# A change to a kernel

A Trainium2 kernel in Tile for eight cores. Each change is traced through the code before it is run; then its result is given, and at the end why.

## The inputs

From the reference program:

~~~python
kernel_name = 'mk_flamingo_gated_d1_seqx_r2_1efce2'
~~~

The reference program's inputs, by name, type and shape, before any split over the cores:

~~~text
x: bfloat16 [16, 100, 512]
ctx_1024: bfloat16 [16, 722, 512]
g_xattn: bfloat16 [1]
g_ffn: bfloat16 [1]
L0_xattn_w_sim: bfloat16 [1536]
L0_xattn_b_sim: bfloat16 [1]
L0_xattn_W_qv: bfloat16 [2048, 512]
L0_xattn_b_qv: bfloat16 [512]
L0_ffn_q_w: bfloat16 [512, 512]
L0_ffn_q_b: bfloat16 [512]
L0_ffn_k_w: bfloat16 [512, 256]
L0_ffn_k_b: bfloat16 [256]
L0_ffn_v_w: bfloat16 [512, 256]
L0_ffn_v_b: bfloat16 [256]
L0_ffn_o_w: bfloat16 [512, 512]
L0_ffn_o_b: bfloat16 [512]
L0_ffn_router_w: bfloat16 [512, 8]
L0_ffn_router_b: bfloat16 [8]
L0_ffn_w1: bfloat16 [8, 512, 1024]
L0_ffn_b1: bfloat16 [8, 1024]
L0_ffn_w2: bfloat16 [8, 1024, 512]
L0_ffn_b2: bfloat16 [8, 512]
~~~

## The kernel

This version passes the check below.

~~~python
import concourse.bass as bass
import concourse.tile as tile
from concourse import mybir
from concourse.kernels.custom_comms.mesh import tile_mesh_allgather_device
BF = mybir.dt.bfloat16
F32 = mybir.dt.float32
AF = mybir.ActivationFunctionType
ALU = mybir.AluOpType
AX = mybir.AxisListType
CORES = ("core_a", "core_b", "hbm")
T = 100
L = 722
NE = 8
def input_shard_spec():
    return {"x": (CORES, None, None), "ctx_1024": (CORES, None, None)}
def kernel(tc, ins, outs):
    nc = tc.nc
    out = outs[0]
    V, S, G, P = nc.vector, nc.scalar, nc.gpsimd, nc.tensor
    with tc.sbuf_pool(name="sb", bufs=1) as sb, tc.psum_pool(name="ps", bufs=1) as psp:
        def t(name, shape, dt=BF):
            return sb.tile(shape, dt, name=name)
        def bank(name, shape, dt=F32, tag="w", bufs=4):
            return psp.tile(shape, dt, name=name, tag=tag, bufs=bufs)
        def row2(ap):
            return ap.rearrange("(o c) -> o c", o=1)
        x_sb = t("x_sb", [T, 2, 512])
        nc.sync.dma_start(out=x_sb[:], in_=ins["x"].rearrange("b t d -> t b d"))
        NR = 12 + 4 + 64
        rows = t("rows", [NR, 128])
        S.dma_start(out=rows[0:12, :], in_=ins["L0_xattn_w_sim"].rearrange("(r c) -> r c", c=128))
        ctx_sb = []
        for b in range(2):
            c = t(f"ctx{b}", [128, 6, 512])
            nc.sync.dma_start(
                out=c[:, 0:5, :],
                in_=ins["ctx_1024"][b, 0:640, :].rearrange("(p t) d -> p t d", t=5),
            )
            nc.sync.dma_start(out=c[0:82, 5, :], in_=ins["ctx_1024"][b, 640:722, :])
            ctx_sb.append(c)
        wqv = sb.tile([128, 16, 512], BF, name="wqv", tag="big")
        for i in (0, 1, 2, 3):
            nc.sync.dma_start(
                out=wqv[:, 4 * i:4 * i + 4, :],
                in_=ins["L0_xattn_W_qv"][512 * i:512 * i + 512, :].rearrange("(k p) n -> p k n", p=128),
            )
        qw = t("qw", [128, 4, 512])
        nc.sync.dma_start(out=qw[:], in_=ins["L0_ffn_q_w"].rearrange("(k p) n -> p k n", p=128))
        kwc = t("kwc", [128, 4, 256])
        nc.sync.dma_start(out=kwc[:], in_=ins["L0_ffn_k_w"].rearrange("(k p) n -> p k n", p=128))
        vw = t("vw", [128, 4, 256])
        nc.sync.dma_start(out=vw[:], in_=ins["L0_ffn_v_w"].rearrange("(k p) n -> p k n", p=128))
        ow = t("ow", [128, 2, 512])
        nc.sync.dma_start(out=ow[:], in_=ins["L0_ffn_o_w"][0:256, :].rearrange("(k p) n -> p k n", p=128))
        w1s, w2s = [], []
        for e in range(NE):
            w1 = sb.tile([128, 4, 1024], BF, name=f"w1_{e}", tag="w1", bufs=5)
            nc.sync.dma_start(out=w1[:], in_=ins["L0_ffn_w1"][e].rearrange("(k p) n -> p k n", p=128))
            w2 = sb.tile([128, 8, 512], BF, name=f"w2_{e}", tag="w2", bufs=5)
            nc.sync.dma_start(out=w2[:], in_=ins["L0_ffn_w2"][e].rearrange("(k p) n -> p k n", p=128))
            w1s.append(w1)
            w2s.append(w2)
        ident = t("ident", [128, 128])
        identf = t("identf", [128, 128], F32)
        ones = t("ones", [128, 512])
        V.memset(ones[:], 1.0)
        V.memset(ident[:], 0.0)
        G.affine_select(out=ident[:], in_=ident[:], compare_op=ALU.not_equal, fill=1.0, base=0,
                        pattern=[[-1, 128]], channel_multiplier=1)
        V.memset(identf[:], 0.0)
        G.affine_select(out=identf[:], in_=identf[:], compare_op=ALU.not_equal, fill=1.0, base=0,
                        pattern=[[-1, 128]], channel_multiplier=1)
        mhalf = t("mhalf", [128, 2], F32)
        V.memset(mhalf[:], -0.5)
        BQ, QBO, KBO, VBO, RBO, GO, LW = 0, 512, 1024, 1536, 1792, 1800, 1804
        line = t("line", [128, LW])
        V.memset(line[:], 0.0)
        G.dma_start(out=line[0:1, GO:GO + 1], in_=row2(ins["g_xattn"]))
        G.dma_start(out=line[0:1, GO + 1:GO + 2], in_=row2(ins["g_ffn"]))
        G.dma_start(out=line[0:1, GO + 2:GO + 3], in_=row2(ins["L0_xattn_b_sim"]))
        G.dma_start(out=line[0:1, BQ:BQ + 512], in_=row2(ins["L0_xattn_b_qv"]))
        for u in range(2):
            G.dma_start(out=line[0:1, QBO:QBO + 512].rearrange("o (h u c) -> o h u c", u=2, c=16)[:, :, u, :],
                        in_=ins["L0_ffn_q_b"].rearrange("(o h c) -> o h c", o=1, c=32)[:, :, 0:16])
            G.dma_start(out=line[0:1, KBO:KBO + 512].rearrange("o (h u c) -> o h u c", u=2, c=16)[:, :, u, :],
                        in_=ins["L0_ffn_k_b"].rearrange("(o h c) -> o h c", o=1, c=16))
        G.dma_start(out=line[0:1, VBO:VBO + 256], in_=row2(ins["L0_ffn_v_b"]))
        G.dma_start(out=line[0:1, RBO:RBO + 8], in_=row2(ins["L0_ffn_router_b"]))
        rw = t("rw", [128, 4, 8])
        G.dma_start(out=rw[:], in_=ins["L0_ffn_router_w"].rearrange("(k p) n -> p k n", p=128))
        rows2 = t("rows2", [68, 128])
        G.dma_start(out=rows2[0:4, :], in_=ins["L0_ffn_o_b"].rearrange("(r c) -> r c", c=128))
        G.dma_start(out=rows2[4:68, :], in_=ins["L0_ffn_b1"].rearrange("e (r c) -> (e r) c", c=128))
        b2_sb = t("b2_sb", [8, 512])
        G.dma_start(out=b2_sb[:], in_=ins["L0_ffn_b2"][:, :])
        vaug = []
        for b in range(2):
            va = t(f"vaug{b}", [T, 16, 17])
            G.memset(va[:], 1.0)
            vaug.append(va)
        lom = t("lom", [128, 1], F32)
        pid_i = t("pid_i", [128, 1], mybir.dt.int32)
        G.iota(pid_i[:], pattern=[[0, 1]], base=0, channel_multiplier=1)
        V.tensor_scalar(out=pid_i[:], in0=pid_i[:], scalar1=4, scalar2=1, op0=ALU.logical_shift_right, op1=ALU.bitwise_and)
        V.tensor_copy(out=lom[:], in_=pid_i[:])
        V.tensor_scalar(out=lom[:], in0=lom[:], scalar1=-1.0, scalar2=None, op0=ALU.mult)
        def junk(n):
            for _ in range(n):
                pj = bank("junk", [128, 512], tag="w", bufs=4)
                P.matmul(pj[:], lhsT=ones[:, 0:128], rhs=ones[:, 0:512], start=True, stop=True)
        W2C, W3C = 4, 8
        OB, B1 = 0, 4
        cols = t("cols", [128, 12], F32)
        colsb = t("colsb", [128, 4])
        cols2 = t("cols2", [128, 68], F32)
        tg = t("tg", [128, 4], F32)
        def ln_stats(src, nm, nb):
            st = t(f"st_{nm}", [T, nb, 6], F32)
            mv = t(f"mv_{nm}", [T, nb, 2], F32)
            for b in range(nb):
                V.bn_stats(out=st[:, b, :], in_=src[b])
            for b in range(nb):
                V.bn_aggr(out=mv[:, b, :], in_=st[:, b, :])
            rs = t(f"rs_{nm}", [T, nb], F32)
            V.tensor_scalar(out=rs[:], in0=mv[:, :, 1], scalar1=1e-5, scalar2=None, op0=ALU.add)
            G.tensor_tensor(out=rs[:], in0=rs[:], in1=mhalf[0:T, 0:nb], op=ALU.pow)
            return mv, rs
        encT = t("encT", [128, 4, 2, T])
        encS = t("encS", [128, 4, 2, T])
        hqT = t("hqT", [128, 4, 2, T])
        ehqT = t("ehqT", [128, 4, 2, T])
        ehcT = t("ehcT", [128, 4, 2, T])
        hsT = t("hsT", [128, 4, 2, T])
        enc = t("enc", [T, 2, 512])
        ctxT = [t(f"ctxT{b}", [128, 4, L]) for b in range(2)]
        m2 = t("m2", [T, 2], F32)
        sims, E, En, ET = [None] * 2, [None] * 2, [None] * 2, [None] * 2
        def ctx_group(b, q):
            wdt = 256 if q < 2 else 210
            pc = bank(f"ctxp{b}_{q}", [128, 4, 256], BF)
            for tt in (2 * q, 2 * q + 1):
                n = 128 if tt < 5 else 82
                o = (tt % 2) * 128
                for k in range(4):
                    P.transpose(pc[:, k, o:o + n], ctx_sb[b][0:n, tt, k * 128:(k + 1) * 128], ident[0:n, 0:n])
            if (q + b) % 2 == 0:
                V.tensor_copy(out=ctxT[b][:, :, q * 256:q * 256 + wdt], in_=pc[:, :, 0:wdt])
            else:
                S.copy(out=ctxT[b][:, :, q * 256:q * 256 + wdt], in_=pc[:, :, 0:wdt])
        def sim_mm(b):
            sims[b] = bank(f"sim{b}", [T, 2, 512], tag="d", bufs=2)
            for h in range(2):
                for k in range(4):
                    P.matmul(sims[b][:, h, 0:361], lhsT=encS[:, k, b, :], rhs=ctxT[b][:, k, h * 361:(h + 1) * 361], start=k == 0, stop=k == 3)
        def sim_soft(b):
            nm = t(f"nm{b}", [T, 1], F32)
            V.tensor_reduce(out=nm[:], in_=sims[b][:, :, 0:361], axis=AX.XY, op=ALU.max, negate=True)
            G.tensor_scalar(out=m2[:, b:b + 1], in0=nm[:], scalar1=-1.0, scalar2=None, op0=ALU.mult)
            E[b] = t(f"E{b}", [T, L])
            rsum = t(f"rsum{b}", [T, 1], F32)
            S.activation(out=E[b][:].rearrange("p (h c) -> p h c", h=2), in_=sims[b][:, :, 0:361], func=AF.Exp, bias=nm[:], accum_out=rsum[:])
            rinv = t(f"rinv{b}", [T, 1], F32)
            V.reciprocal(out=rinv[:], in_=rsum[:])
            En[b] = t(f"En{b}", [T, L])
            V.tensor_scalar(out=En[b][:], in0=E[b][:], scalar1=rinv[:], scalar2=None, op0=ALU.mult)
        def et_mm(b):
            pe = bank(f"ETp{b}", [128, 6, T], BF)
            for tt in range(6):
                n = 128 if tt < 5 else 82
                P.transpose(pe[0:n, tt, :], En[b][:, tt * 128:tt * 128 + n], ident[0:T, 0:T])
            ET[b] = t(f"ET{b}", [128, 6, T])
            V.tensor_copy(out=ET[b][:, 0:3, :], in_=pe[:, 0:3, :])
            S.copy(out=ET[b][:, 3:5, :], in_=pe[:, 3:5, :])
            S.copy(out=ET[b][0:82, 5, :], in_=pe[0:82, 5, :])
        def hq_mm(b):
            ph = bank(f"hqp{b}", [128, 4, T])
            for k in range(4):
                for tt in range(6):
                    n = 128 if tt < 5 else 82
                    P.matmul(ph[:, k, :], lhsT=ctx_sb[b][0:n, tt, k * 128:(k + 1) * 128], rhs=ET[b][0:n, tt, :], start=tt == 0, stop=tt == 5)
            S.copy(out=hqT[:, :, b, :], in_=ph[:])
            V.tensor_tensor(out=ehqT[:, :, b, :], in0=ph[:], in1=encT[:, :, b, :], op=ALU.mult)
        ys = [None] * 2
        def y_part(b, part, kidx, start, stop):
            for k in range(4):
                P.matmul(ys[b][:], lhsT=part[:, k, b, :], rhs=wqv[:, kidx + k, :], start=False, stop=stop and k == 3)
        x2s, bases = [None] * 2, [None] * 2
        def x2_ln(b):
            x2 = t(f"x2_{b}", [T, 512], F32)
            V.scalar_tensor_tensor(out=x2[:], in0=ys[b][:], scalar=tg[0:T, 0:1], in1=x_sb[:, b, :], op0=ALU.mult, op1=ALU.add)
            mv, rs = ln_stats([x2[:]], f"y{b}", 1)
            hs = t(f"hs{b}", [T, 512])
            V.tensor_scalar(out=hs[:], in0=x2[:], scalar1=mv[:, 0, 0:1], scalar2=rs[:, 0:1], op0=ALU.subtract, op1=ALU.mult)
            x2s[b] = (x2, mv, rs)
            return hs
        def base_ops(b):
            x2, mv, rs = x2s[b]
            ab = t(f"ab{b}", [T, 2], F32)
            G.tensor_tensor(out=ab[:, 1:2], in0=rs[:], in1=tg[0:T, 1:2], op=ALU.mult)
            G.tensor_scalar(out=ab[:, 0:1], in0=ab[:, 1:2], scalar1=1.0, scalar2=None, op0=ALU.add)
            G.tensor_tensor(out=ab[:, 1:2], in0=ab[:, 1:2], in1=mv[:, 0, 0:1], op=ALU.mult)
            base = t(f"base{b}", [T, 512], F32)
            G.tensor_scalar(out=base[:], in0=x2[:], scalar1=ab[:, 0:1], scalar2=ab[:, 1:2], op0=ALU.mult, op1=ALU.subtract)
            bases[b] = base
        def hs_tr(b, hs):
            pt = bank(f"hsp{b}", [128, 4, T], BF)
            for k in range(4):
                P.transpose(pt[:, k, :], hs[:, k * 128:(k + 1) * 128], ident[0:T, 0:T])
            S.copy(out=hsT[:, 0:2, b, :], in_=pt[:, 0:2, :])
            V.tensor_copy(out=hsT[:, 2:4, b, :], in_=pt[:, 2:4, :])
        with tc.manual_schedule(engines={mybir.EngineType.PE}):
            junk(9)
            mv, rs = ln_stats([x_sb[:, 0, :], x_sb[:, 1, :]], "x", 2)
            for b in range(2):
                V.tensor_scalar(out=enc[:, b, :], in0=x_sb[:, b, :], scalar1=mv[:, b, 0:1], scalar2=rs[:, b:b + 1], op0=ALU.subtract, op1=ALU.mult)
            colp = bank("colp", [128, 12], BF)
            P.transpose(colp[:], rows[0:12, :], ident[0:12, 0:12])
            V.tensor_copy(out=cols[:], in_=colp[:])
            V.tensor_copy(out=colsb[:], in_=colp[:, 0:4])
            junk(4)
            pt = bank("encp", [128, 4, 2, T], BF)
            for b in range(2):
                for k in range(4):
                    P.transpose(pt[:, k, b, :], enc[:, b, k * 128:(k + 1) * 128], ident[0:T, 0:T])
            for k in range(4):
                if k < 2:
                    V.tensor_scalar(out=encS[:, k], in0=pt[:, k], scalar1=cols[:, W3C + k:W3C + k + 1],
                                    scalar2=cols[:, W2C + k:W2C + k + 1], op0=ALU.mult, op1=ALU.add)
                else:
                    S.activation(out=encS[:, k], in_=pt[:, k], func=AF.Identity, scale=cols[:, W3C + k:W3C + k + 1],
                                 bias=cols[:, W2C + k:W2C + k + 1])
            S.copy(out=encT[:], in_=pt[:])
            for q in range(3):
                ctx_group(0, q)
            sim_mm(0)
            sim_soft(0)
            for q in range(3):
                ctx_group(1, q)
            sim_mm(1)
            sim_soft(1)
            et_mm(0)
            colp2 = bank("colp2", [128, 68], BF)
            P.transpose(colp2[:], rows2[:], ident[0:68, 0:68])
            gp = bank("gp", [128, 3])
            P.matmul(gp[:], lhsT=ones[:, 0:128], rhs=line[:, GO:GO + 3], start=True, stop=True)
            pr = bank("rt", [T, 2])
            for b in range(2):
                for k in range(4):
                    P.matmul(pr[:, b:b + 1], lhsT=encT[:, k, b, :], rhs=colsb[:, k:k + 1], start=k == 0, stop=k == 3)
            S.activation(out=tg[:, 0:2], in_=gp[:, 0:2], func=AF.Tanh)
            V.tensor_copy(out=tg[:, 2:3], in_=gp[:, 2:3])
            V.tensor_scalar(out=tg[:, 3:4], in0=tg[:, 1:2], scalar1=0.3, scalar2=None, op0=ALU.mult)
            V.tensor_copy(out=cols2[:], in_=colp2[:])
            hq_mm(0)
            et_mm(1)
            r = t("r", [T, 2], F32)
            V.scalar_tensor_tensor(out=r[:], in0=m2[:], scalar=tg[0:T, 2:3], in1=pr[:], op0=ALU.add, op1=ALU.add)
            rb = t("rb", [T, 2, 128], F32)
            V.tensor_copy(out=rb[:], in_=r[:].unsqueeze(2).to_broadcast([T, 2, 128]))
            prow = bank("rrow", [128, 2, T])
            for b in range(2):
                P.matmul(prow[:, b, :], lhsT=rb[:, b, :], rhs=identf[0:T, 0:T], start=True, stop=True)
            nR = t("nR", [128, 2], F32)
            V.tensor_reduce(out=nR[:], in_=prow[:], axis=AX.X, op=ALU.max, negate=True)
            hq_mm(1)
            ecol = t("ecol", [T, 2])
            for b in range(2):
                S.activation(out=ecol[:, b:b + 1], in_=r[:, b:b + 1], func=AF.Exp, bias=nR[0:T, b:b + 1])
            phc = bank("hcp", [128, 2, 5])
            for b in range(2):
                for k in range(4):
                    P.matmul(phc[:, b, k:k + 1], lhsT=enc[:, b, k * 128:(k + 1) * 128], rhs=ecol[:, b:b + 1], start=True, stop=True)
                P.matmul(phc[:, b, 4:5], lhsT=ones[0:T, 0:128], rhs=ecol[:, b:b + 1], start=True, stop=True)
            rS = t("rS", [128, 2], F32)
            V.reciprocal(out=rS[:], in_=phc[:, :, 4])
            hc = t("hc", [128, 2, 4], F32)
            V.tensor_tensor(out=hc[:], in0=phc[:, :, 0:4], in1=rS[:].unsqueeze(2).to_broadcast([128, 2, 4]), op=ALU.mult)
            for b in range(2):
                V.tensor_tensor(out=ehcT[:, :, b, :], in0=encT[:, :, b, :], in1=hc[:, b, :].unsqueeze(2).to_broadcast([128, 4, T]), op=ALU.mult)
            for b in range(2):
                ys[b] = bank(f"y{b}", [T, 512], tag="d", bufs=2)
                P.matmul(ys[b][:], lhsT=ones[:, 0:T], rhs=line[:, BQ:BQ + 512], start=True, stop=False)
                y_part(b, encT, 0, True, False)
                y_part(b, hqT, 4, False, False)
                y_part(b, ehqT, 8, False, False)
                y_part(b, ehcT, 12, False, True)
            hss = [x2_ln(b) for b in range(2)]
            for b in range(2):
                base_ops(b)
            qd = t("qd", [128, 4, 16, 2, 16])
            kd = t("kd", [128, 4, 16, 2, 16])
            for u in range(2):
                G.tensor_copy(out=qd[:, :, :, u, :], in_=qw[:].rearrange("p k (h c) -> p k h c", c=32)[:, :, :, 0:16])
                G.tensor_copy(out=kd[:, :, :, u, :], in_=kwc[:].rearrange("p k (h c) -> p k h c", c=16))
            QT = t("QT", [128, 4, 2, T])
            KT = t("KT", [128, 4, 2, T])
            aoT = t("aoT", [128, 2, 2, T])
            for b in range(2):
                hs_tr(b, hss[b])
            for b in range(2):
                pq = bank(f"pq{b}", [128, 4, T])
                pk = bank(f"pk{b}", [128, 4, T])
                for tt in range(4):
                    c = slice(tt * 128, (tt + 1) * 128)
                    P.matmul(pq[:, tt], lhsT=line[:, QBO + tt * 128:QBO + (tt + 1) * 128], rhs=ones[:, 0:T], start=True, stop=False)
                    for k in range(4):
                        P.matmul(pq[:, tt], lhsT=qd[:, k, 4 * tt:4 * tt + 4].rearrange("p h u c -> p (h u c)"), rhs=hsT[:, k, b, :], start=False, stop=k == 3)
                for tt in range(4):
                    P.matmul(pk[:, tt], lhsT=line[:, KBO + tt * 128:KBO + (tt + 1) * 128], rhs=ones[:, 0:T], start=True, stop=False)
                    for k in range(4):
                        P.matmul(pk[:, tt], lhsT=kd[:, k, 4 * tt:4 * tt + 4].rearrange("p h u c -> p (h u c)"), rhs=hsT[:, k, b, :], start=False, stop=k == 3)
                qhi = t(f"qhi{b}", [128, 4, T])
                S.copy(out=qhi[:], in_=pq[:])
                V.scalar_tensor_tensor(out=QT[:, :, b, :], in0=qhi[:], scalar=lom[:], in1=pq[:], op0=ALU.mult, op1=ALU.add)
                S.copy(out=KT[:, :, b, :], in_=pk[:])
            nm16 = [t(f"nm16_{b}", [T, 4, 4]) for b in range(2)]
            def s_mm(b):
                for g in range(2):
                    psn = bank(f"S{b}{g}", [T, 2, 512], tag="d", bufs=2)
                    for a2 in range(2):
                        a = 2 * g + a2
                        for tt in range(4):
                            P.matmul(psn[:, a2, tt * T:(tt + 1) * T], lhsT=QT[32 * a:32 * a + 32, tt, b, :], rhs=KT[32 * a:32 * a + 32, tt, b, :], start=True, stop=True)
                    V.tensor_reduce(out=nm16[b][:, 2 * g:2 * g + 2, :], in_=psn[:, :, 0:400].rearrange("p a (q s) -> p a q s", q=4), axis=AX.X, op=ALU.max, negate=True)
            psts = [[None] * 4 for _ in range(2)]
            def st_mm(b):
                for a in range(4):
                    pst = bank(f"ST{b}{a}", [T, 4, T])
                    psts[b][a] = pst
                    for tt in range(4):
                        P.matmul(pst[:, tt, :], lhsT=KT[32 * a:32 * a + 32, tt, b, :], rhs=QT[32 * a:32 * a + 32, tt, b, :], start=tt == 0, stop=False, skip_group_check=True)
            EA = [[None] * 4 for _ in range(2)]
            def mx_mm(b):
                for a in range(4):
                    pst = psts[b][a]
                    for tt in range(4):
                        P.matmul(pst[:, tt, :], lhsT=nm16[b][:, a, tt:tt + 1].to_broadcast([T, T]), rhs=ident[0:T, 0:T], start=False, stop=tt == 3, skip_group_check=True)
                    EA[b][a] = t(f"EA{b}{a}", [T, 4, T])
                    S.activation(out=EA[b][a][:], in_=pst[:], func=AF.Exp, scale=0.25)
            def v_mm(b):
                pv = bank(f"pv{b}", [T, 256])
                P.matmul(pv[:], lhsT=ones[:, 0:T], rhs=line[:, VBO:VBO + 256], start=True, stop=False)
                for k in range(4):
                    P.matmul(pv[:], lhsT=hsT[:, k, b, :], rhs=vw[:, k, :], start=False, stop=k == 3)
                V.tensor_copy(out=vaug[b][:, :, 0:16], in_=pv[:].rearrange("p (h c) -> p h c", c=16))
            def av_mm(b):
                pao = bank(f"ao{b}", [T, 16, 17])
                for a in range(4):
                    for tt in range(4):
                        h = 4 * tt + a
                        P.matmul(pao[:, h, :], lhsT=EA[b][a][:, tt, :], rhs=vaug[b][:, h, :], start=True, stop=True)
                rec = t(f"rec{b}", [T, 16], F32)
                V.reciprocal(out=rec[:], in_=pao[:, :, 16])
                aon = t(f"aon{b}", [T, 256])
                V.tensor_tensor(out=aon[:].rearrange("p (h c) -> p h c", c=16), in0=pao[:, :, 0:16], in1=rec[:].unsqueeze(2).to_broadcast([T, 16, 16]), op=ALU.mult)
                return aon
            def ao_tr(b, aon):
                pa = bank(f"aoTp{b}", [128, 2, T], BF)
                for k in range(2):
                    P.transpose(pa[:, k, :], aon[:, k * 128:(k + 1) * 128], ident[0:T, 0:T])
                V.tensor_copy(out=aoT[:, :, b, :], in_=pa[:])
            s_mm(0)
            v_mm(0)
            v_mm(1)
            s_mm(1)
            st_mm(0)
            mx_mm(0)
            st_mm(1)
            mx_mm(1)
            aon0 = av_mm(0)
            aon1 = av_mm(1)
            ao_tr(0, aon0)
            ao_tr(1, aon1)
            mT = t("mT", [128, 4, 2, T])
            for th in range(2):
                pm = bank(f"pm{th}", [128, 2, 2, T])
                for u in range(2):
                    tt = 2 * th + u
                    for k in range(2):
                        P.matmul(pm[:, u], lhsT=ow[:, k, tt * 128:(tt + 1) * 128], rhs=aoT[:, k], start=k == 0, stop=k == 1)
                    if u == 0:
                        S.activation(out=mT[:, tt], in_=pm[:, u], func=AF.Identity, bias=cols2[:, OB + tt:OB + tt + 1])
                    else:
                        V.tensor_scalar(out=mT[:, tt], in0=pm[:, u], scalar1=cols2[:, OB + tt:OB + tt + 1], scalar2=None, op0=ALU.add)
            pl = bank("pl", [T, 2, 8])
            for b in range(2):
                P.matmul(pl[:, b, :], lhsT=ones[:, 0:T], rhs=line[:, RBO:RBO + 8], start=True, stop=False)
                for k in range(4):
                    P.matmul(pl[:, b, :], lhsT=mT[:, k, b, :], rhs=rw[:, k, :], start=False, stop=k == 3)
            top = t("top", [T, 2, 8], F32)
            ex = t("ex", [T, 2, 8], F32)
            zs = t("zs", [T, 2], F32)
            nmx = t("nmx", [T, 2], F32)
            V.tensor_reduce(out=nmx[:], in_=pl[:], axis=AX.X, op=ALU.max, negate=True)
            for b in range(2):
                S.activation(out=ex[:, b, :], in_=pl[:, b, :], func=AF.Exp, bias=nmx[:, b:b + 1], accum_out=zs[:, b:b + 1])
            for b in range(2):
                V.max(out=top[:, b, :], in_=pl[:, b, :])
            pr_ = t("prb", [T, 2, 8], F32)
            sm = t("sm", [T, 2], F32)
            for b in range(2):
                V.scalar_tensor_tensor(out=pr_[:, b, :], in0=pl[:, b, :], scalar=top[:, b, 1:2], in1=ex[:, b, :], op0=ALU.is_ge, op1=ALU.mult, accum_out=sm[:, b:b + 1])
            V.scalar_tensor_tensor(out=sm[:], in0=zs[:], scalar=1e-8, in1=sm[:], op0=ALU.mult, op1=ALU.add)
            V.reciprocal(out=sm[:], in_=sm[:])
            comb = t("comb", [T, 2, 8])
            V.tensor_tensor(out=comb[:], in0=pr_[:], in1=sm[:].unsqueeze(2).to_broadcast([T, 2, 8]), op=ALU.mult)
            cb = t("cb", [128, 8, 2, T])
            combT = t("combT", [8, 2, T])
            def cb_mm(es):
                for b in range(2):
                    pcb = bank(f"pcb{b}{es[0]}", [128, 4, T])
                    for u, e in enumerate(es):
                        P.matmul(pcb[:, u, :], lhsT=comb[:, b, e:e + 1].to_broadcast([T, 128]), rhs=ident[0:T, 0:T], start=True, stop=True)
                    V.tensor_copy(out=cb[:, es[0]:es[0] + 4, b, :], in_=pcb[:])
            acc = bank("acc", [128, 2, 512], tag="d", bufs=2)
            pend = []
            first = [True] * 4
            def second(e, f, hw, last):
                for dt_ in range(4):
                    P.matmul(acc[:, dt_ // 2, (dt_ % 2) * 200:(dt_ % 2) * 200 + 200], lhsT=w2s[e][:, f, dt_ * 128:(dt_ + 1) * 128], rhs=hw, start=first[dt_] and dt_ % 2 == 0, stop=last, skip_group_check=True)
                    first[dt_] = False
            def h1_mm(e, f):
                p1 = bank(f"h{e}_{f}", [128, 2 * T])
                for k in range(4):
                    P.matmul(p1[:], lhsT=w1s[e][:, k, f * 128:(f + 1) * 128], rhs=mT[:, k], start=k == 0, stop=k == 3)
                g1 = sb.tile([128, 2 * T], BF, name=f"g{e}_{f}", tag="g1", bufs=5)
                S.activation(out=g1[:], in_=p1[:], func=AF.Gelu, bias=cols2[:, B1 + e * 8 + f:B1 + e * 8 + f + 1])
                return g1
            def hw_op(e, f, g1):
                hw = sb.tile([128, 2 * T], BF, name=f"hw{e}_{f}", tag="hw", bufs=5)
                V.tensor_tensor(out=hw[:], in0=g1[:], in1=cb[:, e].rearrange("p b t -> p (b t)"), op=ALU.mult)
                pend.append((e, f, hw[:]))
            pre = [h1_mm(0, f) for f in range(3)]
            cb_mm((0, 1, 2, 3))
            for f in range(3):
                hw_op(0, f, pre[f])
            for e in range(NE):
                for f in range(8):
                    if e == 0 and f < 3:
                        continue
                    hw_op(e, f, h1_mm(e, f))
                    second(*pend.pop(0), False)
                    if e == 0 and f == 5:
                        cb_mm((4, 5, 6, 7))
                        pct = bank("pct", [8, 2, T], BF)
                        for b in range(2):
                            P.transpose(pct[:, b, :], comb[:, b, :], ident[0:T, 0:T])
                        V.tensor_copy(out=combT[:], in_=pct[:])
                    if e == 1 and f == 0:
                        for dt_ in range(4):
                            P.matmul(acc[:, dt_ // 2, (dt_ % 2) * 200:(dt_ % 2) * 200 + 200], lhsT=b2_sb[:, dt_ * 128:(dt_ + 1) * 128], rhs=combT[:], start=False, stop=False, skip_group_check=True)
            while pend:
                it = pend.pop(0)
                second(*it, not pend)
        moT = t("moT", [128, 4, 2, T])
        V.tensor_copy(out=moT[:, 0:2].rearrange("p a b t -> p (a b t)"), in_=acc[:, 0, 0:400])
        S.copy(out=moT[:, 2:4].rearrange("p a b t -> p (a b t)"), in_=acc[:, 1, 0:400])
        mine = t("mine", [T, 2, 512])
        for b in range(2):
            po = bank(f"po{b}", [T, 512], BF)
            for k in range(4):
                P.transpose(po[:, k * 128:(k + 1) * 128], moT[:, k, b, :], ident[:])
            V.scalar_tensor_tensor(out=mine[:, b, :], in0=po[:], scalar=tg[0:T, 3:4], in1=bases[b][:], op0=ALU.mult, op1=ALU.add)
        every = sb.tile([T, 8, 2, 512], BF, name="every", tag="big")
        tile_mesh_allgather_device(
            tc, every[:].rearrange("p r b d -> p r (b d)"), mine[:].rearrange("p b d -> p (b d)"),
            "R p f -> S p R f", replica_groups=[list(range(8))],
        )
        nc.sync.dma_start(out=out.rearrange("(r b) t d -> t r b d", r=8), in_=every[:])
~~~

## The check

Each version is built for the chip and then run in the instruction-level simulator with its race detector on. The run must end, and the outputs must be finite and agree with the reference within bounds. A version can fail by a data race, a semaphore race, a deadlock, NaN or inf, wrong values, a read of memory that it has not written, or a refusal by the build. The simulator fills memory that was never written with NaN and refuses most reads of bytes that still belong to an earlier tile. Tile gives a tile its slot at its first write; tiles of one tag take their slots in the order in which the code first writes them, while other ready work may be reordered; a deadlock over slots is found when the kernel is built. The race detector takes semaphore waits and drains, with what follows from them, as order. Queue order serves between TensorE's matmuls and transposes, except in the row-tile case below; on another engine it does not order a compute instruction's write after an earlier compute instruction's read, whatever the distance. It also counts as data races, when nothing orders them, two engines on one PSUM bank and 32-partition quadrant, reads included; two matmuls from different row tiles of one tiling mode into one bank and quadrant; and two Pool instructions in which different Q7 cores both read or both write the same 16 partitions, the cores being counted from each operand's start partition. A wait on an engine's compute instruction covers its earlier compute instructions. Most reads of SBUF or PSUM bytes last written under another tensor's name are refused, padding included.

## Change 1, to the kernel above

~~~diff
--- before.py
+++ after.py
@@ -24,6 +24,9 @@
             return psp.tile(shape, dt, name=name, tag=tag, bufs=bufs)
         def row2(ap):
             return ap.rearrange("(o c) -> o c", o=1)
+        BQ, QBO, KBO, VBO, RBO, GO, LW = 0, 512, 1024, 1536, 1792, 1800, 1804
+        line = t("line", [128, LW])
+        V.memset(line[:], 0.0)
         x_sb = t("x_sb", [T, 2, 512])
         nc.sync.dma_start(out=x_sb[:], in_=ins["x"].rearrange("b t d -> t b d"))
         NR = 12 + 4 + 64
@@ -52,6 +55,15 @@
         nc.sync.dma_start(out=vw[:], in_=ins["L0_ffn_v_w"].rearrange("(k p) n -> p k n", p=128))
         ow = t("ow", [128, 2, 512])
         nc.sync.dma_start(out=ow[:], in_=ins["L0_ffn_o_w"][0:256, :].rearrange("(k p) n -> p k n", p=128))
+        rw = t("rw", [128, 4, 8])
+        nc.sync.dma_start(out=rw[:], in_=ins["L0_ffn_router_w"].rearrange("(k p) n -> p k n", p=128))
+        nc.sync.dma_start(out=line[0:1, VBO:VBO + 256], in_=row2(ins["L0_ffn_v_b"]))
+        nc.sync.dma_start(out=line[0:1, RBO:RBO + 8], in_=row2(ins["L0_ffn_router_b"]))
+        rows2 = t("rows2", [68, 128])
+        nc.sync.dma_start(out=rows2[0:4, :], in_=ins["L0_ffn_o_b"].rearrange("(r c) -> r c", c=128))
+        nc.sync.dma_start(out=rows2[4:68, :], in_=ins["L0_ffn_b1"].rearrange("e (r c) -> (e r) c", c=128))
+        b2_sb = t("b2_sb", [8, 512])
+        nc.sync.dma_start(out=b2_sb[:], in_=ins["L0_ffn_b2"][:, :])
         w1s, w2s = [], []
         for e in range(NE):
             w1 = sb.tile([128, 4, 1024], BF, name=f"w1_{e}", tag="w1", bufs=5)
@@ -70,29 +82,19 @@
         V.memset(identf[:], 0.0)
         G.affine_select(out=identf[:], in_=identf[:], compare_op=ALU.not_equal, fill=1.0, base=0,
                         pattern=[[-1, 128]], channel_multiplier=1)
+        econst = t("econst", [128, 16], F32)
+        V.memset(econst[:], 2.718281828459045)
         mhalf = t("mhalf", [128, 2], F32)
         V.memset(mhalf[:], -0.5)
-        BQ, QBO, KBO, VBO, RBO, GO, LW = 0, 512, 1024, 1536, 1792, 1800, 1804
-        line = t("line", [128, LW])
-        V.memset(line[:], 0.0)
-        G.dma_start(out=line[0:1, GO:GO + 1], in_=row2(ins["g_xattn"]))
-        G.dma_start(out=line[0:1, GO + 1:GO + 2], in_=row2(ins["g_ffn"]))
-        G.dma_start(out=line[0:1, GO + 2:GO + 3], in_=row2(ins["L0_xattn_b_sim"]))
-        G.dma_start(out=line[0:1, BQ:BQ + 512], in_=row2(ins["L0_xattn_b_qv"]))
         for u in range(2):
             G.dma_start(out=line[0:1, QBO:QBO + 512].rearrange("o (h u c) -> o h u c", u=2, c=16)[:, :, u, :],
                         in_=ins["L0_ffn_q_b"].rearrange("(o h c) -> o h c", o=1, c=32)[:, :, 0:16])
             G.dma_start(out=line[0:1, KBO:KBO + 512].rearrange("o (h u c) -> o h u c", u=2, c=16)[:, :, u, :],
                         in_=ins["L0_ffn_k_b"].rearrange("(o h c) -> o h c", o=1, c=16))
-        G.dma_start(out=line[0:1, VBO:VBO + 256], in_=row2(ins["L0_ffn_v_b"]))
-        G.dma_start(out=line[0:1, RBO:RBO + 8], in_=row2(ins["L0_ffn_router_b"]))
-        rw = t("rw", [128, 4, 8])
-        G.dma_start(out=rw[:], in_=ins["L0_ffn_router_w"].rearrange("(k p) n -> p k n", p=128))
-        rows2 = t("rows2", [68, 128])
-        G.dma_start(out=rows2[0:4, :], in_=ins["L0_ffn_o_b"].rearrange("(r c) -> r c", c=128))
-        G.dma_start(out=rows2[4:68, :], in_=ins["L0_ffn_b1"].rearrange("e (r c) -> (e r) c", c=128))
-        b2_sb = t("b2_sb", [8, 512])
-        G.dma_start(out=b2_sb[:], in_=ins["L0_ffn_b2"][:, :])
+        G.dma_start(out=line[0:1, GO:GO + 1], in_=row2(ins["g_xattn"]))
+        G.dma_start(out=line[0:1, GO + 1:GO + 2], in_=row2(ins["g_ffn"]))
+        G.dma_start(out=line[0:1, GO + 2:GO + 3], in_=row2(ins["L0_xattn_b_sim"]))
+        G.dma_start(out=line[0:1, BQ:BQ + 512], in_=row2(ins["L0_xattn_b_qv"]))
         vaug = []
         for b in range(2):
             va = t(f"vaug{b}", [T, 16, 17])
@@ -184,6 +186,14 @@
         def y_part(b, part, kidx, start, stop):
             for k in range(4):
                 P.matmul(ys[b][:], lhsT=part[:, k, b, :], rhs=wqv[:, kidx + k, :], start=False, stop=stop and k == 3)
+        def y_begin(b):
+            ys[b] = bank(f"y{b}", [T, 512], tag="d", bufs=2)
+            P.matmul(ys[b][:], lhsT=ones[:, 0:T], rhs=line[:, BQ:BQ + 512], start=True, stop=False)
+            y_part(b, encT, 0, True, False)
+        def y_end(b):
+            y_part(b, hqT, 4, False, False)
+            y_part(b, ehqT, 8, False, False)
+            y_part(b, ehcT, 12, False, True)
         x2s, bases = [None] * 2, [None] * 2
         def x2_ln(b):
             x2 = t(f"x2_{b}", [T, 512], F32)
@@ -208,7 +218,7 @@
                 P.transpose(pt[:, k, :], hs[:, k * 128:(k + 1) * 128], ident[0:T, 0:T])
             S.copy(out=hsT[:, 0:2, b, :], in_=pt[:, 0:2, :])
             V.tensor_copy(out=hsT[:, 2:4, b, :], in_=pt[:, 2:4, :])
-        with tc.manual_schedule(engines={mybir.EngineType.PE}):
+        with tc.manual_schedule(engines={mybir.EngineType.PE, mybir.EngineType.Pool}):
             junk(9)
             mv, rs = ln_stats([x_sb[:, 0, :], x_sb[:, 1, :]], "x", 2)
             for b in range(2):
@@ -238,7 +248,6 @@
                 ctx_group(1, q)
             sim_mm(1)
             sim_soft(1)
-            et_mm(0)
             colp2 = bank("colp2", [128, 68], BF)
             P.transpose(colp2[:], rows2[:], ident[0:68, 0:68])
             gp = bank("gp", [128, 3])
@@ -250,8 +259,10 @@
             S.activation(out=tg[:, 0:2], in_=gp[:, 0:2], func=AF.Tanh)
             V.tensor_copy(out=tg[:, 2:3], in_=gp[:, 2:3])
             V.tensor_scalar(out=tg[:, 3:4], in0=tg[:, 1:2], scalar1=0.3, scalar2=None, op0=ALU.mult)
-            V.tensor_copy(out=cols2[:], in_=colp2[:])
+            y_begin(0)
+            et_mm(0)
             hq_mm(0)
+            y_begin(1)
             et_mm(1)
             r = t("r", [T, 2], F32)
             V.scalar_tensor_tensor(out=r[:], in0=m2[:], scalar=tg[0:T, 2:3], in1=pr[:], op0=ALU.add, op1=ALU.add)
@@ -277,16 +288,10 @@
             V.tensor_tensor(out=hc[:], in0=phc[:, :, 0:4], in1=rS[:].unsqueeze(2).to_broadcast([128, 2, 4]), op=ALU.mult)
             for b in range(2):
                 V.tensor_tensor(out=ehcT[:, :, b, :], in0=encT[:, :, b, :], in1=hc[:, b, :].unsqueeze(2).to_broadcast([128, 4, T]), op=ALU.mult)
-            for b in range(2):
-                ys[b] = bank(f"y{b}", [T, 512], tag="d", bufs=2)
-                P.matmul(ys[b][:], lhsT=ones[:, 0:T], rhs=line[:, BQ:BQ + 512], start=True, stop=False)
-                y_part(b, encT, 0, True, False)
-                y_part(b, hqT, 4, False, False)
-                y_part(b, ehqT, 8, False, False)
-                y_part(b, ehcT, 12, False, True)
+            y_end(0)
+            y_end(1)
+            V.tensor_copy(out=cols2[:], in_=colp2[:])
             hss = [x2_ln(b) for b in range(2)]
-            for b in range(2):
-                base_ops(b)
             qd = t("qd", [128, 4, 16, 2, 16])
             kd = t("kd", [128, 4, 16, 2, 16])
             for u in range(2):
@@ -295,9 +300,7 @@
             QT = t("QT", [128, 4, 2, T])
             KT = t("KT", [128, 4, 2, T])
             aoT = t("aoT", [128, 2, 2, T])
-            for b in range(2):
-                hs_tr(b, hss[b])
-            for b in range(2):
+            def qk_mm(b):
                 pq = bank(f"pq{b}", [128, 4, T])
                 pk = bank(f"pk{b}", [128, 4, T])
                 for tt in range(4):
@@ -359,18 +362,26 @@
                 for k in range(2):
                     P.transpose(pa[:, k, :], aon[:, k * 128:(k + 1) * 128], ident[0:T, 0:T])
                 V.tensor_copy(out=aoT[:, :, b, :], in_=pa[:])
+            hs_tr(0, hss[0])
+            qk_mm(0)
+            hs_tr(1, hss[1])
             s_mm(0)
+            qk_mm(1)
+            st_mm(0)
+            mx_mm(0)
+            s_mm(1)
             v_mm(0)
             v_mm(1)
-            s_mm(1)
-            st_mm(0)
-            mx_mm(0)
+            aon0 = av_mm(0)
             st_mm(1)
             mx_mm(1)
-            aon0 = av_mm(0)
+            ao_tr(0, aon0)
             aon1 = av_mm(1)
-            ao_tr(0, aon0)
             ao_tr(1, aon1)
+            dmy = t("dmy", [1, 1])
+            S.activation(out=dmy[:], in_=EA[1][3][0:1, 0, 0:1], func=AF.Gelu)
+            for b in range(2):
+                base_ops(b)
             mT = t("mT", [128, 4, 2, T])
             for th in range(2):
                 pm = bank(f"pm{th}", [128, 2, 2, T])
@@ -392,14 +403,16 @@
             zs = t("zs", [T, 2], F32)
             nmx = t("nmx", [T, 2], F32)
             V.tensor_reduce(out=nmx[:], in_=pl[:], axis=AX.X, op=ALU.max, negate=True)
-            for b in range(2):
-                S.activation(out=ex[:, b, :], in_=pl[:, b, :], func=AF.Exp, bias=nmx[:, b:b + 1], accum_out=zs[:, b:b + 1])
+            dl = t("dl", [T, 2, 8], F32)
+            V.tensor_tensor(out=dl[:], in0=pl[:], in1=nmx[:].unsqueeze(2).to_broadcast([T, 2, 8]), op=ALU.add)
+            G.tensor_tensor(out=ex[:], in0=econst[0:T, :].rearrange("p (b e) -> p b e", b=2), in1=dl[:], op=ALU.pow)
             for b in range(2):
                 V.max(out=top[:, b, :], in_=pl[:, b, :])
             pr_ = t("prb", [T, 2, 8], F32)
             sm = t("sm", [T, 2], F32)
             for b in range(2):
                 V.scalar_tensor_tensor(out=pr_[:, b, :], in0=pl[:, b, :], scalar=top[:, b, 1:2], in1=ex[:, b, :], op0=ALU.is_ge, op1=ALU.mult, accum_out=sm[:, b:b + 1])
+            V.tensor_reduce(out=zs[:], in_=ex[:], axis=AX.X, op=ALU.add)
             V.scalar_tensor_tensor(out=sm[:], in0=zs[:], scalar=1e-8, in1=sm[:], op0=ALU.mult, op1=ALU.add)
             V.reciprocal(out=sm[:], in_=sm[:])
             comb = t("comb", [T, 2, 8])
@@ -423,20 +436,20 @@
                 p1 = bank(f"h{e}_{f}", [128, 2 * T])
                 for k in range(4):
                     P.matmul(p1[:], lhsT=w1s[e][:, k, f * 128:(f + 1) * 128], rhs=mT[:, k], start=k == 0, stop=k == 3)
-                g1 = sb.tile([128, 2 * T], BF, name=f"g{e}_{f}", tag="g1", bufs=5)
+                g1 = sb.tile([128, 2 * T], BF, name=f"g{e}_{f}", tag="g1", bufs=6)
                 S.activation(out=g1[:], in_=p1[:], func=AF.Gelu, bias=cols2[:, B1 + e * 8 + f:B1 + e * 8 + f + 1])
                 return g1
             def hw_op(e, f, g1):
-                hw = sb.tile([128, 2 * T], BF, name=f"hw{e}_{f}", tag="hw", bufs=5)
+                hw = sb.tile([128, 2 * T], BF, name=f"hw{e}_{f}", tag="hw", bufs=6)
                 V.tensor_tensor(out=hw[:], in0=g1[:], in1=cb[:, e].rearrange("p b t -> p (b t)"), op=ALU.mult)
                 pend.append((e, f, hw[:]))
-            pre = [h1_mm(0, f) for f in range(3)]
+            pre = [h1_mm(0, f) for f in range(4)]
             cb_mm((0, 1, 2, 3))
-            for f in range(3):
+            for f in range(4):
                 hw_op(0, f, pre[f])
             for e in range(NE):
                 for f in range(8):
-                    if e == 0 and f < 3:
+                    if e == 0 and f < 4:
                         continue
                     hw_op(e, f, h1_mm(e, f))
                     second(*pend.pop(0), False)
~~~

### Trace

1. The hunks in order.
 - `line` and its memset move to the top.
 - `rw`, two `line` pieces, `rows2` and `b2_sb` go to `nc.sync`, ahead of the `w1`/`w2` loop.
 - `econst` [128,16] F32 is added; the `GO`/`BQ` pieces now follow the `QBO`/`KBO` pieces on G.
 - `y_begin`/`y_end` split the y group (tag "d", 2 slots).
 - `manual_schedule` also covers Pool.
 - `et_mm(0)` moves after `y_begin(0)`, and `y_begin(1)` sits between `hq_mm(0)` and `et_mm(1)`.
 - The `cols2` copy moves after `y_end(1)`, so `colp2` (tag "w", 4 slots) may live longer.
 - `base_ops` moves after `ao_tr(1)`.
 - `qk_mm`, `s_mm`, `st_mm`, `mx_mm`, `v_mm` and `av_mm` are reordered; `dmy` Gelu is added.
 - Router `ex` becomes a Pool pow over `dl`; `zs` becomes a reduce.
 - `g1` and `hw` get 6 slots; `pre` becomes 4 deep.

2. `line`: who writes each byte? `V.memset(line[:], 0.0)` covers all 1804 columns. The DMAs then write row 0: VBO 1792-256=1536..1791, RBO 1792..1799, GO 1800..1802, BQ 0..511, QBO 512..1023, KBO 1024..1535. The pieces are disjoint. All follow the memset by a tracked write-after-write on one tile. Rows 1..127 stay zero, so `ones[:, 0:T]` over 128 rows sums only row 0. Every later read has a writer under the same name.

3. Can the sync queue block? `w1_5` needs `w1_0` back, which needs `h1_mm(0,7)`. That needs `mT`, hence `cols2`, `rows2` and `ow`. These loads stand before the loop, as do `rw`, `b2_sb` and the `line` pieces. The `line` pieces wait for the V memset. `w2_5` needs `second(0,7)`, which needs nothing later than `w1_1`. No cycle. All moved DMAs are plain copies without a cast as far as the printed code shows, so a sync issue suits them.

4. PSUM size: "d" is [T,2,512] F32, 4 KiB, 2 slots, 4 banks; "w" is 4 banks. That makes 8 and is unchanged.

5. Tag "d" order: sim0, sim1, y0, y1, S00, S01, S10, S11, acc. y0 takes sim0's slot and waits for `V.tensor_reduce` and the Exp of `sim_soft(0)`. Neither needs a later matmul. y1 waits for `sim_soft(1)`, whose `sim_mm(1)` precedes on PE. S00 waits for the `x2_ln(0)` read of y0, S01 for `x2_ln(1)`; `y_end(1)` is already issued. `s_mm(1)` waits for the reduces of `s_mm(0)`. Closed.

6. Does interleaving break the open y groups? The `start=True` of y0 clears bits only in y0's own bank. Between `y_begin` and `y_end`, PE writes "w" banks and y1's separate slot. The Trainium skill says clearing is confined to the output's bank and the quadrants it writes. The rest use `start=False`, so the sum is the same 16 terms plus bias. `stop` only on the last. Closed.

7. Tag "w" around `colp2`: is there a cycle? In order: colp2, gp, rt, ETp0, hqp0, ETp1, rrow, hqp1, hcp. If hqp0 lands on colp2's slot, PE waits for `V.tensor_copy(out=cols2[:], in_=colp2[:])`. That copy needs only colp2. V is outside the manual set, so the ready copy can go ahead of its text position. If another slot is free it is used instead: gp is freed by `tg`, ETp0 by its copies, rt by `r`. `r` needs `m2` and `tg`, both produced from earlier PE work. No wait leads back to a later matmul.

8. Pool in text order: pow for x, `m2` for 0 and 1, pow for y0, y1, the `qd`/`kd` copies, `base_ops` twice, then `ex`. Does any wait on something behind it? The y pows need `y_end`, which needs `ehcT`, `hc`, `ecol`, `r` and `m2`: all earlier. `qd`/`kd` precede `qk_mm(0)` without needing it. `base_ops` needs `x2`, `rs`, `mv`, `tg`. `ex` needs `dl`, from `pl` on PE, which does not need `base_ops`. No cycle. All operands start at partition 0, so each Q7 core keeps its own 16 partitions; tracked dependencies remain under the manual order.

9. Attention order. `qk_mm(0)` reads hsT for b=0; `s_mm(0)` and `st_mm(0)` read QT/KT for b=0. `hs_tr(1)` precedes `qk_mm(1)`, which precedes `s_mm(1)`. `st_mm(0)` fills all 4 "w" slots and `mx_mm(0)` comes next on PE; its `nm16[0]` comes from `s_mm(0)` on V, so nothing behind it is needed. Then pv0, pv1 and ao0 reuse slots freed by the Exps. `st_mm(1)` needs those three back: V copies, reciprocal and multiply free them. `mx_mm(1)` has `nm16[1]` already. `av_mm(0)` follows both `v_mm(0)` and the `EA[0]` writes. Closed.

10. Row tiles: in `s_mm`, `a = 2*g+a2` gives each 32-row tile its own bank, and the next occupant of a slot waits for the reader. In `st_mm` each `a` has its own pst. The reorder keeps this.

11. `dmy`: [1,1] BF from `EA[1][3][0:1, 0, 0:1]`, written in `mx_mm(1)`. SBUF to SBUF on S; the result is unused. Legal.

12. Router. `dl = pl + nmx`, with one PSUM input. `G.tensor_tensor(... op=ALU.pow)` reads `econst` and `dl`, both SBUF, as Pool requires. `econst[0:T,:]` viewed as [T,2,8] matches. The base is e, positive, and `dl` ≤ 0, so results lie in [0,1] and the maximum gives 1: neither NaN nor overflow. `zs` is written by the reduce before the `scalar=1e-8` line reads it. `sm` has its `accum_out` as before. Same formula in F32, so values stay within rounding.

13. Expert loop. `pre` uses h0_0..h0_3; each is freed by a Gelu, `pl` by V reads. `g1` holds 4, then pcb00 and pcb10 follow. `pend` is 4 after the pre-stage. At f=4, hw4 is written and second(0) pops; f=5 writes hw5; f=6 writes hw6 in slot 0, freed by second(0) two trips earlier. A middle trip is the same: 5 live of 6. The last four drain in `while pend`, and `not pend` marks the last. `acc` opens at (0,4) with `first`, before the b2 matmul at (1,0); combT is written at (0,5).

14. SBUF, in bytes padded to 32. Inputs and weights: 123136. Constants, line and vaug, with `rw`, `rows2` and `b2_sb`: 7840 → 130976. enc/hq/hs group, ctxT, E, ET: 31552 → 162528. x2, hs, base: 10240 → 172768. rb, qd, kd, QT, KT, aoT, qhi: 14816 → 187584. EA, aon, mT, cb, combT: 12640 → 200224. g1 and hw at 5: 4160 → 204384. moT, mine: 3648 → 208032. Small tiles: 1792 → 209824. The change adds 832+64+64+32=992 → 210816, under about 208 KiB. Scratch inside the allgather helper is not printed.

15. `base_ops` late: `bases` is read only at `mine`, after it; x2, mv and rs have their own names and persist.

16. No fault was met. The riskiest places are the PSUM slot held by `colp2`, closed by its copy depending on nothing else, and the Pool pow for `ex`, closed by the SBUF tiles `econst` and `dl`. SBUF is tight but adds up. The forecast is a pass.

Verdict before the run: it passes the check (chance of passing: 83 in 100).

### Result

The version passed the check.

## Why change 1 passed

A near version deadlocked:

~~~text
concourse.bass_interp.DeadlockException: Deadlock detected!
Tile w1_5_154 (needed by I-155, InstDMACopy from kernel.py::70) is waiting for a slot of tag 'w1' of pool 'sb' (bufs=5); all of that tag's slots are held by w1_0_134, w1_1_138, w1_2_142, w1_3_146, w1_4_150.
Tile w2_5_156 (needed by I-157, InstDMACopy from kernel.py::72) is waiting for a slot of tag 'w2' of pool 'sb' (bufs=5); all of that tag's slots are held by w2_0_136, w2_1_140, w2_2_144, w2_3_148, w2_4_152.
Tile aoTp0_805 (needed by I-806, InstMatmult from kernel.py::363) is waiting for a slot of tag 'w' of pool 'ps' (bufs=4); all of that tag's slots are held by ST10_785, ST11_790, ST12_795, ST13_800.
[cut]
~~~

From that version to this one:

~~~diff
--- before.py
+++ after.py
@@ -375,6 +375,6 @@
             aon0 = av_mm(0)
             st_mm(1)
+            mx_mm(1)
             ao_tr(0, aon0)
-            mx_mm(1)
             aon1 = av_mm(1)
             ao_tr(1, aon1)
~~~

The order easiest to break is that of tag `w`, which has four slots. `st_mm(1)` opens ST10 to ST13 and so takes all four. Each leaves its slot only after the Exp in `mx_mm(1)`, `S.activation(out=EA[b][a][:], in_=pst[:], func=AF.Exp, scale=0.25)`, which needs the `start=False` matmuls just before it.

PE is under `tc.manual_schedule`, so its matmuls issue in text order. In the near version `ao_tr(0, aon0)` stood between `st_mm(1)` and `mx_mm(1)`. Its transpose I-806 wants a slot for `aoTp0`, while the matmuls that would free one stand behind it on PE. The message says so: `aoTp0_805` waits, and tag `w` is held by `ST10_785, ST11_790, ST12_795, ST13_800`. The `w1_5` and `w2_5` entries are likely only consequences: their slots are freed by expert matmuls further on.

In the passing version `mx_mm(1)` directly follows `st_mm(1)` and allocates no `w` tile. Its inputs `nm16[1]` and `ident` come from earlier work, so the Exps free the slots before `aoTp0` is first written. The deciding rule, slots given at first write with tag `w` holding four, comes from the check's text, `bufs=4` and the message.

On a chip. No chip run of this version is shown, and a pass in the simulator leaves that open.

The trace in hindsight. Step 9 decided it: `st_mm(1)` fills the four `w` slots and `mx_mm(1)` already has `nm16[1]`. It did not spell out that no `w` tile may come between the two, which is the near version's fault. Step 16 ranked `colp2` and the pow above this place.

Step 13 holds in "freed by second(0) two trips earlier". The trip at f=4 pops the pending entry f=0 and f=5 pops f=1; hw0_6 at f=6 reuses the slot of hw0_0, and the `second` that reads that was issued at f=4, so two trips is right; "5 live of 6" is the count of `hw` tiles in `pend` just after each append.

The pass settles that the build finds space and no slot cycle. The helper's scratch in step 14 stays unprinted.

To carry over. When PE is manually ordered and a stage fills every slot of a PSUM tag with open accumulation groups, check that no other first write to that tag is placed before the matmuls that let those groups be read.
